# A change to a kernel

A Trainium2 kernel in raw Bass. Each change is traced through the code before it is run; then its result is given, and at the end why.

## The inputs

From the reference program:

~~~python
kernel_name = 'mk_xattn_seq_d1_seqx_r2_0a49e6'
~~~

The reference program's inputs, by name, type and shape:

~~~text
x: float32 [8, 1024, 512]
ctx_1024: float32 [8, 64, 512]
L0_xattn_wq: float32 [512, 512]
L0_xattn_wk: float32 [512, 512]
L0_xattn_wv: float32 [512, 512]
L0_xattn_bq: float32 [512]
L0_xattn_bk: float32 [512]
L0_xattn_bv: float32 [512]
L0_xattn_wo: float32 [512, 512]
L0_xattn_bo: float32 [512]
L0_xattn_ln1_g: float32 [512]
L0_xattn_ln1_b: float32 [512]
L0_xattn_ln2_g: float32 [512]
L0_xattn_ln2_b: float32 [512]
L0_xattn_w1: float32 [512, 2048]
L0_xattn_b1: float32 [2048]
L0_xattn_w2: float32 [2048, 512]
L0_xattn_b2: float32 [512]
~~~

## The kernel

This version passes the check below. Parts that the changes do not touch are left out, as marked.

~~~python
from contextlib import ExitStack
import numpy as np
import concourse.bass as bass
from concourse import mybir
F32 = mybir.dt.float32
F16 = mybir.dt.float16
BF16 = mybir.dt.bfloat16
I32 = mybir.dt.int32
ALU = mybir.AluOpType
ACT = mybir.ActivationFunctionType
AX_X = mybir.AxisListType.X
AX_XY = mybir.AxisListType.XY
P = 128
D = 512
KT = D // P
HEADS = 16
HD = D // HEADS
GH = P // HD
BATCH = 8
SQ = 1024
SC = 64
NCTX = BATCH * SC
FF = 2048
NJ = FF // P
CHUNK = 512
TT = CHUNK // P
HALF = CHUNK // 2
NCHUNK = BATCH * SQ // CHUNK
# ... lines 29 to 31 left out
TINY = 1e-18
# ... lines 33 to 37 left out
PLAN = {
# ... lines 39 to 44 left out
    23: [("V", 0), ("V", 1)], 24: [("V", 2), ("V", 3)],
    25: [("O", 0), ("O", 1), ("G", 0), ("O", 2), ("G", 1), ("D", 0), ("O", 3), ("G", 2), ("D", 1),
         ("G", 3), ("D", 2), ("D", 3)],
    27: [("N", 0), ("N", 1), ("N", 2), ("N", 3)],
# ... lines 49 to 71 stand in the diff
    eng.wait_ge(sem, value)
def cross_attention_block(nc, x, context, wq, wk, wv, bq, bk, bv, wo, bo,
# ... lines 74 to 77 left out
    with ExitStack() as ctx:
        def sb(name, shape, dt):
            return ctx.enter_context(nc.sbuf_tensor(name, shape, dt))
        def sem(name):
            return ctx.enter_context(nc.semaphore(name))
        wq_hi, wq_lo = (sb(n, [P, KT, D], F16) for n in ("wq_hi", "wq_lo"))
        wo_hi, wo_lo = (sb(n, [P, KT, D], F16) for n in ("wo_hi", "wo_lo"))
        PIECE = KT * D
        N1, N2 = FF // D, NJ // KT
# ... lines 87 to 91 left out
        w1_raw = [w2_all[:, :].bitcast(F32)[:, n * PIECE:(n + 1) * PIECE].rearrange("p (k n) -> p k n", k=KT)
                  for n in range(N1)]
        early = [w1_all[:, n * PIECE:(n + 1) * PIECE].rearrange("p (k n) -> p k n", k=KT) for n in range(6)]
        wk_hi, wk_lo, wv_hi, wv_lo, ctxT_hi, ctxT_lo = early
        early_f32 = w1_all[:, 6 * PIECE:].bitcast(F32)
        bv_row = early_f32[:, 0:D]
# ... lines 98 to 109 left out
        q_full = [carve(CHUNK) for _ in range(2)]
# ... lines 111 to 129 left out
        ctx_raw, wk_raw, wv_raw, wq_raw, wo_raw = (raw(raw_at, n) for n in range(5))
        unused = arena[:, gelu_at + PIECE:gelu_at + PIECE + PIECE // 2].bitcast(BF16)
# ... lines 132 to 136 left out
        aT_hi, aT_lo = act_T[:, 0], act_T[:, 1]
        qT_words = sb("qT", [P, 2 * KT * CHUNK], F16)
        qT = qT_words[:, :].rearrange("p (a k n) -> p a k n", a=2, k=KT)
        phl = qT_words[:, :].rearrange("p (t a n) -> p t a n", t=2, a=2)
        qT_hi, qT_lo = qT[:, 0], qT[:, 1]
# ... lines 142 to 148 stand in the diff
        v_sb = sb("v_sb", [P, 2, BATCH, D], F16)
        bo_row = sb("bo_row", [P, D], F32)
        b2_row = sb("b2_row", [P, D], F32)
# ... lines 152 to 154 left out
        W2_ORDER = (2, 3, 0, 1)
        NV = 6 * KT + NJ
        vec_rows = sb("vec_rows", [NV, P], F32)
        cols = sb("cols", [P, NV], F32)
        BQ, BK, G1, B1LN, G2, B2LN, B1F = (KT * n for n in range(7))
        bqp = sb("bqp", [P, KT], F32)
        bkp = sb("bkp", [P, KT], F32)
# ... lines 162 to 181 stand in the diff
        mv = sb("mv", [P, 2 * TT, 2], F32)
        ve = sb("ve", [P, 2 * TT], F32)
# ... lines 184 to 187 left out
        def col(n):
            return scales[:, n:n + 1]
        ff2_ps = ctx.enter_context(nc.psum_tensor("ff2_ps", [P, TT, D], F32))
# ... lines 191 to 200 stand in the diff
        vecs_loaded = sem("vecs_loaded")
        bv_loaded = sem("bv_loaded")
# ... lines 203 to 205 left out
        cols_ps = sem("cols_ps")
        cols_set = sem("cols_set")
# ... lines 208 to 218 stand in the diff
        conv_lo = sem("conv_lo")
        kv_ps = sem("kv_ps")
        wv_scaled = sem("wv_scaled")
        wv_out = sem("wv_out")
        kv_full_set, kv_hi, kv_out = (sem(n) for n in ("kv_full_set", "kv_hi", "kv_out"))
        v_biased = sem("v_biased")
        v_moved = sem("v_moved")
# ... lines 226 to 232 left out
        (t_ps, q_ps, s_ps, v_ps, o_ps, h_ps, ff1_done, ff2_done) = (sem(n) for n in (
            "t_ps", "q_ps", "s_ps", "v_ps", "o_ps", "h_ps", "ff1_done", "ff2_done"))
# ... lines 235 to 239 left out
        t_hi, t_lo, q_out, q_hi, q_lo, s_max, s_sub, e_set, s_sum, s_rec, p_norm = (sem(n) for n in (
            "t_hi", "t_lo", "q_out", "q_hi", "q_lo", "s_max", "s_sub", "e_set", "s_sum", "s_rec", "p_norm"))
# ... lines 242 to 249 left out
        CONV_K = convert_pieces(wk_raw, lambda k: col(AK), wk_hi, wk_lo)
        CONV_Q = convert_pieces(wq_raw, lambda k: gs1[:, k:k + 1], wq_hi, wq_lo)
# ... lines 252 to 259 left out
        CONV_FIRST = len(conversions)
        for piece, n in ((convert_w2, 0), (convert_w1, 1), (convert_w1, 2), (convert_w2, 1), (convert_w1, 3),
                         (convert_w2, 2), (convert_w2, 3)):
# ... lines 263 to 270 stand in the diff
                elif position < 7:
                    n = [2 * position - 5, 2 * position - 4]
                else:
                    n = [position + 2]
# ... lines 275 to 292 left out
        def _(sp):
            sp.dma_start(ctx_raw, ctx_rows).then_inc(ctx_loaded, 16)
            sp.dma_start(wk_raw, wk.rearrange("(k p) n -> p k n", p=P)).then_inc(w_loaded[W_K], 16)
            row = 0
            for v in (bq, bk, ln1_g, ln1_b, ln2_g, ln2_b, b1):
# ... lines 298 to 308 stand in the diff
                for q in range(GH):
                    for e in range(2):
                        at = (8 * s + 2 * q + e) * HD
                        sp.dma_start(wo_raw[q * HD:(q + 1) * HD, 2 * s + e], wo[at:at + HD, :]
                                     ).then_inc(w_loaded[W_O], 16)
# ... lines 314 to 321 left out
            def move_values(n, batches):
                even, odd = slice(batches.start, batches.stop, 2), slice(batches.start + 1, batches.stop, 2)
                sp.wait_ge(kv_out, KT + batches.stop // 2)
                for a in range(2):
                    for half in (slice(0, SC), slice(SC, P)):
                        sp.dma_start(v_sb[half, a, odd, :], v_sb[SC:P, a, even, :]).then_inc(v_moved, 16)
# ... lines 328 to 335 stand in the diff
                sp.dma_start_transpose(pT_blocks[t],
                                       prob_halves(c, t).rearrange("p a n -> p (a n)")).then_inc(z_moved[t], 16)
            def load_x(c, t):
                sp.wait_ge(x1_set, 4 * c + t + 1)
                sp.dma_start(x_sb[:, t], x_tiles[4 * c + (TT + t)]).then_inc(x_loaded[t], 16)
            def move_norm(c, n, into, moved):
                t = n % TT
                sp.wait_ge(n_lo, 8 * c + (n - 7))
                sp.sem_inc(moves_begun, 1)
                sp.dma_start_transpose(into[:, :, :, t * P:(t + 1) * P].rearrange("p a k n -> p (a k) n"),
                                       norm_hl[:, t].rearrange("p a n -> p (a n)")).then_inc(moved[t], 16)
            def slot(c, par, attn, ff, batch):
# ... lines 348 to 356 stand in the diff
                        sp.wait_ge(conv_lo, len(conversions))
                    for t in range(TT):
# ... lines 359 to 376 left out
        def _(pool):
# ... lines 378 to 383 left out
                                    base=0, pattern=[[0, HEADS // 2], [-1, SC]], channel_multiplier=1).then_inc(const_set, 1)
            def rstd_of(c, n):
# ... lines 386 to 400 stand in the diff
            def values_low(n):
# ... lines 402 to 410 stand in the diff
                    for a in range(2):
                        keys = kT_sb[:, a, :, bass.ds(batch * SC, SC)]
                        nc.gpsimd.tensor_tensor(
                            kblk[:, a], keys.unsqueeze(2).to_broadcast([P, KT, 2, SC]),
                            mask_k[:, :].unsqueeze(1).unsqueeze(3).to_broadcast([P, KT, 2, SC]),
                            ALU.mult).then_inc(blk_set, 1)
# ... lines 417 to 424 left out
                def normalise(t):
                    pool.wait_ge(s_rec, 4 * c + t + 1)
                    pr = probs[t].rearrange("p (h k) -> p h k", k=SC)
                    nc.gpsimd.tensor_tensor(pr, pr, rsum[:, t, :].unsqueeze(2).to_broadcast([P, HEADS, SC]),
                                            ALU.mult).then_inc(p_norm, 1)
                def add_b2():
                    pool.wait_ge(ln_out, 8 * c)
                    for t in range(TT):
                        nc.gpsimd.tensor_tensor(x1[1 - par][:, t], x1[1 - par][:, t], b2_row[:, :], ALU.add
                                                ).then_inc(x1b_set, 1)
                if not attn:
# ... lines 436 to 449 stand in the diff
                else:
                    if batch is not None:
                        pool.wait_ge(v_ps, 4 * c)
                        pool.wait_ge(q_ps, 4 * c + 1)
# ... lines 454 to 467 left out
        def _(act):
# ... lines 469 to 475 stand in the diff
                    if n == conv_w1[piece] - KT and piece >= N1 // 2:
                        act.wait_ge(conv_lo, conv_w2[piece - N1 // 2])
                nc.scalar.activation(hi, src, ACT.Copy, scale=scale).then_inc(conv_hi, 1)
# ... lines 479 to 508 stand in the diff
                    done, into, hi = (t_ps, t_hi, aT_hi) if kind == "T" else (h_ps, h_hi, hT[par][:, 0])
                    act.wait_ge(done, 4 * c + t + 1)
                    nc.scalar.activation(hi[:, :, t * P:(t + 1) * P], bank.rearrange("p (k n) -> p k n", k=KT),
                                         ACT.Copy).then_inc(into, 1)
                elif kind in "GA":
                    ahead, n = (0, TT + t) if kind == "G" else (1, t)
                    if ahead and isinstance(c, int) and c == NCHUNK - 1:
# ... lines 516 to 522 stand in the diff
                    act.wait_ge(q_ps, 4 * c + t + 1)
# ... lines 524 to 531 stand in the diff
                    nc.scalar.activation(probs[t], probs[t], ACT.Exp, scale=col(CE)).then_inc(e_set, 1)
                elif kind == "Z":
                    act.wait_ge(p_norm, 4 * c + t + 1)
                    if t < 2:
                        act.wait_ge(s_ps, 4 * c + TT)
                        wait(act, z_moved[t], 16 * c)
# ... lines 538 to 547 left out
            def values_full(n):
                act.wait_ge(kv_ps, KT + n + 1)
                act.wait_ge(kv_out, KT + n - 1)
                nc.scalar.activation(kv_full[n % 2], ff1_ps[:, n % 2, :], ACT.Copy, scale=col(CV)
                                     ).then_inc(kv_full_set, 1)
# ... lines 553 to 571 stand in the diff
                    if first and 2 * g == BIAS_COLUMNS_AT:
                        bias_rows(1, D, bias_rows_sb)
                    if ff and g < NJ:
# ... lines 575 to 577 left out
                        else:
                            wait(act, g_lo, NJ * c + (-NJ))
                        nc.scalar.activation(gelu_full[g % 2], ff1_ps[:, g % 2, :], ACT.Gelu,
                                             bias=b1p[:, g:g + 1], scale=col(C1)).then_inc(g_full, 1)
                    for position in (2 * g, 2 * g + 1):
# ... lines 583 to 598 stand in the diff
            links = [0]
            def link(ins):
                links[0] += 1
                ins.then_inc(chain, 1)
                dve.wait_ge(chain, links[0])
# ... lines 604 to 608 left out
            for h in range(GH):
                last = nc.vector.memset(mask_k[HD * h:HD * (h + 1), h % 2:h % 2 + 1], 1.0)
# ... lines 611 to 644 left out
            def maximum_rows(n):
                w = widths[n]
                dve.wait_ge(rows_ps[n], 1)
                link(nc.vector.reduce_max(row_max[0:w, n:n + 1], turned[n], AX_X))
                nc.vector.tensor_scalar(on_diagonal[0:w, n, 0:w], ident[0:w, 0:w], row_max[0:w, n:n + 1], None,
                                        ALU.mult).then_inc(diagonal_set[n], 1)
# ... lines 651 to 653 left out
            def absmax(n, src, axis=AX_X, done=None):
                nc.vector.tensor_reduce(maxima[:, n:n + 1], src, axis, ALU.max, apply_absolute_value=True
                                        ).then_inc(done or chain, 1)
                links[0] += done is None
            dve.wait_ge(ctx_loaded, 16)
            absmax(MC, ctx_raw, AX_XY)
            dve.wait_ge(w_loaded[W_K], 16)
            absmax(MK, wk_raw, AX_XY)
            dve.wait_ge(cols_ps, 1)
            nc.vector.tensor_copy(cols[:, :], at_ps[:, 0, 0:NV]).then_inc(cols_set, 1)
# ... lines 664 to 674 stand in the diff
                return power[:, first:(first if last is None else last) + 1]
            def r(first, last=None):
                return inverse[:, first:(first if last is None else last) + 1]
            def gm(first, last=None):
                return gmax[:, first:(first if last is None else last) + 1]
            def sc(first, last=None):
                return scales[:, first:(first if last is None else last) + 1]
            def times(out, *terms):
                src, *rest = terms
                if len(rest) == 1:
                    link(nc.vector.tensor_scalar(out, src, rest[0], None, ALU.mult))
                else:
                    link(nc.vector.tensor_scalar(out, src, rest[0], rest[1], ALU.mult, ALU.mult))
            def powers(first, last):
                link(nc.vector.tensor_scalar(a(first, last).bitcast(I32), bounds(first, last).bitcast(I32),
                                             0x7F800000, None, ALU.bitwise_and))
# ... lines 691 to 706 stand in the diff
                dve.wait_ge(ctx_hi, k + 1)
# ... lines 708 to 715 stand in the diff
            def first_stats(t):
# ... lines 717 to 725 stand in the diff
                times(sc(AQ), r(LQ), 2.0 ** 13)
                times(gs1[:, :], cols[:, G1:G1 + KT], col(AQ))
                times(sc(SQY), r(LBQ), 2.0 ** 14)
# ... lines 729 to 769 stand in the diff
                low(aT_lo[:, :, rows], at_ps[:, t % 2, :].rearrange("p (k n) -> p k n", k=KT), 1.0,
                    aT_hi[:, :, rows], t_lo)
                if t < 2:
                    norm_apply(c, t + 2, x_sb[:, t + 2])
            T_step(0, 0)
            T_step(0, 1)
            for n in range(CONV_K, CONV_Q):
# ... lines 777 to 791 stand in the diff
                        w2_scales()
                for n in conversions_at(c, position):
                    convert(n)
            def slot(c, par, attn, ff, batch):
                last = isinstance(c, int) and c == NCHUNK - 1
                def step(kind, t):
                    bank = at_ps[:, t % 2, :]
# ... lines 799 to 888 left out
        def _(pe):
            def triple(out_ap, pairs):
                last, n = None, 3 * len(pairs)
                i = 0
                for (s_hi, s_lo), (m_hi, m_lo) in pairs:
                    for s, m in ((s_hi, m_hi), (s_hi, m_lo), (s_lo, m_hi)):
                        last = nc.tensor.matmul(out_ap, s, m, start=(i == 0), stop=(i == n - 1))
                        i += 1
                return last
            pe.wait_ge(const_set, 1)
            pe.wait_ge(ctx_loaded, 16)
            for k in range(KT):
                for n in range(KT):
                    last = nc.tensor.transpose(ff2_ps[:, k, n * P:(n + 1) * P], ctx_raw[:, n, k * P:(k + 1) * P],
                                               ident[:, :])
            last.then_inc(ctxT_ps, 1)
            pe.wait_ge(vecs_loaded, 7 * 16)
            nc.tensor.transpose(at_ps[:, 0, 0:NV], vec_rows[:, :], ident[0:NV, 0:NV]).then_inc(cols_ps, 1)
# ... lines 907 to 914 stand in the diff
                nc.tensor.matmul(spread[n], ones[0:widths[n], :], on_diagonal[0:widths[n], n, 0:widths[n]],
                                 start=True, stop=True).then_inc(gmax_ps[n], 1)
            def bias_rows(n, ln_b, weight):
                quarter = P // KT
                for k in range(KT):
                    for m in range(KT):
                        w = weight(k, m)
                        last = nc.tensor.matmul(bias_bank[n][m * quarter:(m + 1) * quarter, 0:w.shape[-1]],
                                                cols[:, ln_b + k:ln_b + k + 1].to_broadcast([P, quarter]), w,
                                                start=(k == 0), stop=(k == KT - 1))
                last.then_inc(bias_rows_ps[n], 1)
            def bias_columns(n, width, rows):
                pe.wait_ge(bias_rows_set[n], 1)
                for b in range(width // P):
                    last = nc.tensor.transpose(bias_cols[n][:, b * P:(b + 1) * P], rows[:, b * P:(b + 1) * P],
                                               ident[:, :])
                last.then_inc(biases_ps[n], 1)
            pe.wait_ge(cols_set, 1)
            maximum_rows(0)
# ... lines 934 to 940 stand in the diff
                                               ident[:, :])
                last.then_inc(done, 1)
            def T_step(c, t):
                pe.wait_ge(ln_out, 8 * c + t + 1)
                if t < 2:
                    wait(pe, h_lo, 4 * c + (t - 1))
# ... lines 947 to 979 stand in the diff
                def step(kind, t):
                    bank = at_ps[:, t % 2, :]
                    rows = slice(t * P, (t + 1) * P)
                    if kind == "T":
# ... lines 984 to 993 stand in the diff
                            pe.wait_ge(q_out, 4 * c + (t - 1))
                        triple(bank, [((wq_hi[:, k, rows], wq_lo[:, k, rows]), (aT_hi[:, k], aT_lo[:, k]))
                                      for k in range(KT)]).then_inc(q_ps, 1)
                    elif kind == "S":
# ... lines 998 to 1005 left out
                        for g in range(KT):
                            for i, (s, a) in enumerate(((0, 0), (0, 1), (1, 0))):
                                for e in range(2):
                                    half = slice(SC * e, SC * (e + 1))
                                    last = nc.tensor.matmul(halves(c, t)[:, e, g * P:(g + 1) * P], qT[half, s, g, rows],
# ... lines 1011 to 1041 left out
                    elif kind == "H":
# ... lines 1043 to 1047 left out
                        transposes(xhat[:, t % 2, :], bank, h_ps)
                old = hT[1 - par]
                for g in range(GROUPS):
# ... lines 1051 to 1060 stand in the diff
                            pe.wait_ge(conv_lo, conv_w1[g // KT])
                        if g == 0 and isinstance(c, int) and c == 1:
# ... lines 1063 to 1070 left out
                        cut = slice(g % KT * P, (g % KT + 1) * P)
# ... lines 1072 to 1119 left out
~~~

## The check

Each version is built for the chip and then run in the instruction-level simulator with its race detector on. The run must end, and the outputs must be finite and agree with the reference within bounds. A version can fail by a data race, a semaphore race, a deadlock, NaN or inf, wrong values, a read of memory that it has not written, or a refusal by the build. The simulator fills memory that was never written with NaN and refuses most reads of bytes that still belong to an earlier tile.

## Change 1, to the kernel above

~~~diff
--- before.py
+++ after.py
@@ -49,23 +49,26 @@
     29: [("A", 0), ("A", 1), ("C", 0), ("A", 2)], 30: [("C", 1), ("A", 3), ("C", 2)], 31: [("C", 3)],
 }
 PLAN_FIRST = {
-    0: [("Q", 0)], 1: [("Q", 1)], 2: [("Q", 2)], 3: [("Q", 3)],
-    4: [("S", 0)], 5: [("W", 2)], 6: [("S", 1), ("E", 0), ("U", 0)], 7: [("W", 3)],
-    8: [("S", 2), ("E", 1), ("U", 1)], 9: [("S", 3), ("E", 2), ("U", 2)], 10: [("E", 3), ("U", 3)],
-    12: [("Z", 0), ("L", 0)], 13: [("Z", 1), ("L", 1)], 14: [("Z", 2), ("L", 2)], 15: [("Z", 3), ("L", 3)],
-    16: [("V", 0), ("V", 1)], 17: [("V", 2), ("V", 3)],
+    0: [("Q", 0), ("Q", 1)], 2: [("Q", 2)], 3: [("Q", 3)],
+    4: [("S", 0), ("S", 1)], 5: [("E", 0)], 6: [("U", 0), ("S", 2), ("E", 1)],
+    7: [("W", 0), ("X", 0), ("Y", 0), ("U", 1)], 8: [("S", 3), ("E", 2), ("Z", 0), ("L", 0)],
+    9: [("W", 1), ("U", 2), ("E", 3)], 10: [("X", 1), ("U", 3), ("Z", 1), ("L", 1)],
+    11: [("W", 2), ("X", 2)], 12: [("Z", 2), ("L", 2)], 13: [("W", 3), ("Z", 3), ("L", 3)],
+    14: [("Y", 1)], 15: [("Y", 2)], 16: [("X", 3), ("Y", 3)],
+    17: [("V", 0), ("V", 1)], 18: [("V", 2), ("V", 3)],
     19: [("O", 0)], 20: [("O", 1)], 21: [("O", 2)], 22: [("O", 3)],
     23: [("H", 0)], 24: [("H", 1)], 25: [("H", 2)], 26: [("H", 3)],
     27: [("N", 0), ("N", 1)], 28: [("N", 2), ("N", 3)],
     29: [("A", 0), ("A", 1), ("C", 0), ("A", 2)], 30: [("C", 1), ("A", 3), ("C", 2)], 31: [("C", 3)],
 }
-W1_SUMS_AT = (0, 1, 2)
-W2_SUMS_AT = (3, 4, 20, 21)
+W1_SUMS_AT = (0, 2, 4, 6)
+W2_SUMS_AT = (19, 20, 21, 22)
 BIAS_ROWS_AT, BIAS_COLUMNS_AT = 10, 12
-SCALES_AT = 14
-REDUCE_AT = {2: (12, 14), 3: (24, 26)}
-CONV_FROM = 15
-W2_SCALES_AT = 26
+FF_BIAS_AT, SCALES_AT = 13, 16
+REDUCE_AT = {2: (0, 0), 3: (14, 16), 4: (22, 24)}
+CONV_AT = {13: (0, 1, 2, 3), 17: (4, 5), 18: (6, 7)}
+VALUES_AT = 3
+W2_SCALES_AT = 25
 def wait(eng, sem, value):
     if isinstance(value, int) and value <= 0:
         return
@@ -142,7 +145,7 @@
         phl_spare = norm_hl[:, :, :, :].rearrange("p (u v) a n -> p u (v a n)", u=2).rearrange(
             "p u (a n) -> p u a n", a=2)
         def spare(c, t):
-            return t >= 2
+            return t >= 2 and isinstance(c, int) and c == 0
         def prob_halves(c, t):
             return phl_spare[:, t - 2] if spare(c, t) else phl[:, t % 2]
         kT_sb = sb("kT_sb", [P, 2, KT, NCTX], F16)
@@ -162,20 +165,20 @@
         b1p = sb("b1p", [P, NJ], F32)
         gs1 = sb("gs1", [P, KT], F32)
         gs2 = sb("gs2", [P, KT], F32)
-        MC, MK, MV, MBK, MBV, MQ, MG1, MBQ, MO, MG2, MB1, M1 = range(12)
+        MC, MK, MBK, MG1, MG2, MQ, MBQ, MV, MO, MBV, MB1, M1 = range(12)
         M2 = M1 + N1
-        ROUNDS = (slice(MC, MQ), slice(MQ, MO), slice(MO, M2), slice(M2, M2 + N2))
+        ROUNDS = (slice(MC, MQ), slice(MQ, MV), slice(MV, MB1), slice(MB1, M2), slice(M2, M2 + N2))
         maxima = sb("maxima", [P, M2 + N2], F32)
         gmax = sb("gmax", [P, M2 + N2], F32)
-        row_max = sb("row_max", [P, 4], F32)
-        on_diagonal = sb("on_diagonal", [P, 4, 8], F32)
+        row_max = sb("row_max", [P, 5], F32)
+        on_diagonal = sb("on_diagonal", [P, 5, 8], F32)
         ones = sb("ones", [P, P], F32)
-        LC, LK, LV, LBK, LBV, LQ, LBQ, L1, LO, LBG, L2 = range(11)
+        LC, LK, LBK, LQ, LBQ, LV, LO, LBV, L1, LBG, L2 = range(11)
         bound = sb("bound", [P, 11], F32)
         power = sb("power", [P, 11], F32)
         inverse = sb("inverse", [P, 11], F32)
         tmp = sb("tmp", [P, 2], F32)
-        AC, AK, AV, SK, SV, CK, CV, AQ, SQY, CQ, CE, A1, AO, SG, C1, CO, A2, C2 = range(18)
+        AC, AK, SK, CK, AQ, SQY, CQ, CE, AV, AO, SV, CV, CO, A1, SG, C1, A2, C2 = range(18)
         scales = sb("scales", [P, 18], F32)
         minus_half = sb("minus_half", [P, 1], F32)
         stats = sb("stats", [P, 2 * TT, 6], F32)
@@ -191,10 +194,11 @@
         ff1_ps = ctx.enter_context(nc.psum_tensor("ff1_ps", [P, 2, CHUNK], F32))
         at_ps = ctx.enter_context(nc.psum_tensor("at_ps", [P, 2, CHUNK], F32))
         widths = [r.stop - r.start for r in ROUNDS]
-        turned = [(at_ps[:, 0, :] if n < 2 else ff2_ps[:, 3, :])[0:w, P:2 * P] for n, w in enumerate(widths)]
-        spread = [(at_ps[:, 0, :] if n < 2 else ff2_ps[:, 3, :])[:, 2 * P:2 * P + w] for n, w in enumerate(widths)]
-        bias_bank = (at_ps[:, 1, :], ff1_ps[:, 0, :])
-        bias_cols = (at_ps[:, 0, :], ff1_ps[:, 1, :])
+        round_bank = (at_ps[:, 0, :], ff2_ps[:, 3, :], ff2_ps[:, 3, :], ff2_ps[:, 2, :], ff2_ps[:, 3, :])
+        turned = [bank[0:w, P:2 * P] for bank, w in zip(round_bank, widths)]
+        spread = [bank[:, 2 * P:2 * P + w] for bank, w in zip(round_bank, widths)]
+        bias_bank = (at_ps[:, 1, :], ff2_ps[:, 2, :])
+        bias_cols = (at_ps[:, 0, :], ff2_ps[:, 3, :])
         w_loaded = [sem(f"w_loaded{n}") for n in range(4 + N1 + N2)]
         W_K, W_V, W_Q, W_O, W_1, W_2 = 0, 1, 2, 3, 4, 4 + N1
         ctx_loaded = sem("ctx_loaded")
@@ -208,11 +212,12 @@
         ctxT_ps = sem("ctxT_ps")
         bias_rows_ps, bias_rows_set, biases_ps = ([sem(f"{n}{i}") for i in range(2)] for n in (
             "bias_rows_ps", "bias_rows_set", "biases_ps"))
-        max_ready, scales_ready, rows_ps, diagonal_set, gmax_ps = ([sem(f"{n}{i}") for i in range(4)] for n in (
+        max_ready, scales_ready, rows_ps, diagonal_set, gmax_ps = ([sem(f"{n}{i}") for i in range(5)] for n in (
             "max_ready", "scales_ready", "rows_ps", "diagonal_set", "gmax_ps"))
         sums_ready = sem("sums_ready")
         kv_scales_ready = sem("kv_scales_ready")
         chain = sem("chain")
+        table_set = sem("table_set")
         pool_chain = sem("pool_chain")
         ctx_hi, ctx_lo = sem("ctx_hi"), sem("ctx_lo")
         conv_hi = sem("conv_hi")
@@ -263,8 +268,7 @@
             piece(n)
         def conversions_at(c, position):
             if isinstance(c, int) and c == 0:
-                n = position - CONV_FROM
-                return [CONV_Q + n] if 0 <= n < CONV_FIRST - CONV_Q else []
+                return [CONV_Q + n for n in CONV_AT.get(position, ())]
             if isinstance(c, int) and c == 1:
                 if position < 4:
                     n = [position - 1] if position else []
@@ -298,11 +302,11 @@
                 n = v.shape[0] // P
                 sp.dma_start(vec_rows[row:row + n, :], v.rearrange("(k p) -> k p", p=P)).then_inc(vecs_loaded, 16)
                 row += n
-            sp.dma_start(wv_raw, wv.rearrange("(k p) n -> p k n", p=P)).then_inc(w_loaded[W_V], 16)
-            sp.dma_start(bv_row, bv.rearrange("(a n) -> a n", a=1).to_broadcast([P, D])).then_inc(bv_loaded, 16)
             sp.dma_start(wq_raw, wq.rearrange("(k p) n -> p k n", p=P)).then_inc(w_loaded[W_Q], 16)
             for t in range(TT):
                 sp.dma_start(x_sb[:, t], x_tiles[t]).then_inc(x_loaded[t], 16)
+            sp.dma_start(wv_raw, wv.rearrange("(k p) n -> p k n", p=P)).then_inc(w_loaded[W_V], 16)
+            sp.dma_start(bv_row, bv.rearrange("(a n) -> a n", a=1).to_broadcast([P, D])).then_inc(bv_loaded, 16)
             for v, dst in ((bo, bo_row[:, :]), (b2, b2_row[:, :])):
                 sp.dma_start(dst, v.rearrange("(a n) -> a n", a=1).to_broadcast([P, D])).then_inc(rows_loaded, 16)
             for s in range(2):
@@ -328,8 +332,6 @@
                 sp.wait_ge(v_moved, (6 * n + 4) * 16)
                 for a in range(2):
                     sp.dma_start(v_sb[SC:P, a, even, :], v_sb[0:SC, a, even, :]).then_inc(v_moved, 16)
-            move_values(0, slice(0, 2))
-            move_values(1, slice(2, BATCH))
             def move_probs(c, t):
                 sp.wait_ge(z_lo, 4 * c + t + 1)
                 sp.sem_inc(moves_begun, 1)
@@ -348,9 +350,12 @@
                 first = isinstance(c, int) and c == 0
                 loads = attn and not (isinstance(c, int) and c == NCHUNK - 1)
                 if attn:
+                    if first:
+                        move_values(0, slice(0, 2))
                     for t in range(TT):
                         move_probs(c, t)
-                    if isinstance(c, int) and c == 0:
+                    if first:
+                        move_values(1, slice(2, BATCH))
                         for n in W2_ORDER[2:]:
                             load_w2(n)
                     if isinstance(c, int) and c == 1:
@@ -386,15 +391,15 @@
                 pool.wait_ge(ln_ve, 8 * c + n + 1)
                 nc.gpsimd.tensor_tensor(rstd[:, n:n + 1], ve[:, n:n + 1], minus_half[:, :], ALU.pow
                                         ).then_inc(ln_rstd, 1)
-            for k in range(KT):
-                pool.wait_ge(wv_scaled, k + 1)
-                nc.gpsimd.tensor_tensor(wv_lo[:, k], wv_raw[:, k], wv_hi[:, k], ALU.subtract).then_inc(wv_out, 1)
+            for n in range(2):
+                rstd_of(0, n)
             pool.wait_ge(const_dve, 1)
             for m in range(KT):
                 pool.wait_ge(kv_hi, m + 1)
                 nc.gpsimd.tensor_tensor(kT_sb[:, 1, m], kv_full[m % 2], kT_sb[:, 0, m], ALU.subtract
                                         ).then_inc(kv_out, 1)
-                rstd_of(0, m)
+                if m < 2:
+                    rstd_of(0, 2 + m)
             def values_bias(n):
                 pool.wait_ge(kv_full_set, KT + n + 1)
                 nc.gpsimd.tensor_tensor(kv_full[n % 2], kv_full[n % 2], bv_row, ALU.add).then_inc(v_biased, 1)
@@ -402,9 +407,6 @@
                 pool.wait_ge(kv_hi, KT + n + 1)
                 nc.gpsimd.tensor_tensor(v_sb[:, 1, 2 * n], kv_full[n % 2], v_sb[:, 0, 2 * n], ALU.subtract
                                         ).then_inc(kv_out, 1)
-            for n in range(2):
-                values_bias(n)
-                values_low(n)
             def slot(c, par, attn, ff, batch):
                 first = isinstance(c, int) and c == 0
                 def key_blocks():
@@ -436,14 +438,21 @@
                     add_b2()
                     return
                 if first:
+                    pool.wait_ge(kv_out, KT)
                     key_blocks()
+                    for k in range(KT):
+                        pool.wait_ge(wv_scaled, k + 1)
+                        nc.gpsimd.tensor_tensor(wv_lo[:, k], wv_raw[:, k], wv_hi[:, k], ALU.subtract
+                                                ).then_inc(wv_out, 1)
+                    values_bias(0)
+                    values_low(0)
+                    for t in range(TT):
+                        normalise(t)
+                    for n in range(1, KT):
+                        values_bias(n)
+                        values_low(n)
                     pool.wait_ge(v_moved, 6 * 16)
                     batch_values()
-                    for n in range(2, KT):
-                        values_bias(n)
-                        values_low(n)
-                    for t in range(TT):
-                        normalise(t)
                     pool.wait_ge(v_moved, 12 * 16)
                     pool.wait_ge(rows_loaded, 2 * 16)
                     add_bo()
@@ -469,7 +478,7 @@
             def convert(n):
                 src, scale, hi, lo = conversions[n]
                 if n == CONV_FIRST:
-                    act.wait_ge(scales_ready[3], 1)
+                    act.wait_ge(scales_ready[4], 1)
                 for piece in range(N2):
                     if n == conv_w2[piece] - KT:
                         act.wait_ge(conv_lo, conv_w1[piece])
@@ -479,30 +488,37 @@
             def magnitudes(n, sums_before):
                 act.wait_ge(w_loaded[n], HEADS * 16 if n == W_O else 16)
                 wait(act, sums_ready, sums_before)
-                src, column = ((wo_raw, MO) if n == W_O else (w1_raw[n - W_1], M1 + n - W_1) if n < W_2 else
+                src, column = ((wq_raw, MQ) if n == W_Q else (wv_raw, MV) if n == W_V else (wo_raw, MO) if n == W_O else (w1_raw[n - W_1], M1 + n - W_1) if n < W_2 else
                                (w2_raw[n - W_2], M2 + n - W_2))
                 nc.scalar.activation(unused, src.rearrange("p k n -> p (k n)"), ACT.Abs,
                                      accum_out=maxima[:, column:column + 1]).then_inc(sums_ready, 1)
             def bias_rows(n, width, into):
                 act.wait_ge(bias_rows_ps[n], 1)
                 nc.scalar.activation(into, bias_bank[n][:, 0:width], ACT.Copy).then_inc(bias_rows_set[n], 1)
+            act.wait_ge(chain, 3)
+            nc.scalar.activation(unused[:, 0:1], minus_half[:, :], ACT.Copy).then_inc(table_set, 1)
+            act.wait_ge(table_set, 1)
+            magnitudes(W_Q, 0)
             act.wait_ge(ctxT_ps, 1)
             act.wait_ge(scales_ready[0], 1)
             for k in range(KT):
                 nc.scalar.activation(ctxT_hi[:, k], ctxT_banks[k], ACT.Copy, scale=col(AC)).then_inc(ctx_hi, 1)
                 convert(k)
-            bias_rows(0, P, q_full[0][:, 0:P])
-            for k in range(KT):
-                nc.scalar.activation(wv_hi[:, k], wv_raw[:, k], ACT.Copy, scale=col(AV))
-                nc.scalar.activation(wv_raw[:, k], wv_raw[:, k], ACT.Copy, scale=col(AV)).then_inc(wv_scaled, 1)
+                if k == 1:
+                    bias_rows(0, P, q_full[0][:, 0:P])
             act.wait_ge(kv_scales_ready, 1)
-            for m in range(KT):
+            def keys_out(m):
                 act.wait_ge(kv_ps, m + 1)
                 if m >= 2:
                     act.wait_ge(kv_out, m - 1)
                 for into, done in ((kv_full[m % 2], kv_full_set), (kT_sb[:, 0, m], kv_hi)):
                     nc.scalar.activation(into, ff1_ps[:, m % 2, :], ACT.Identity,
                                          bias=bkp[:, m:m + 1], scale=col(CK)).then_inc(done, 1)
+            def values_scaled():
+                act.wait_ge(scales_ready[2], 1)
+                for k in range(KT):
+                    nc.scalar.activation(wv_hi[:, k], wv_raw[:, k], ACT.Copy, scale=col(AV))
+                    nc.scalar.activation(wv_raw[:, k], wv_raw[:, k], ACT.Copy, scale=col(AV)).then_inc(wv_scaled, 1)
             def step(c, par, kind, t):
                 bank = at_ps[:, t % 2, :]
                 if kind in "TH":
@@ -516,7 +532,7 @@
                         return
                     act.wait_ge(ln_out, 8 * c + (8 * ahead + n + 1))
                     wait(act, q_moved[t] if kind == "G" else h_moved[t], 16 * c)
-                    if kind == "G" or isinstance(c, int) and c == 0:
+                    if isinstance(c, int) and c == 0:
                         act.wait_ge(z_moved[2 + t // 2], 16 * c + 16)
                     nc.scalar.activation(norm_hl[:, t, 0], xhat[:, t % 2], ACT.Copy).then_inc(n_hi, 1)
                 elif kind == "Q":
@@ -524,8 +540,9 @@
                     wait(act, q_lo, 4 * c + (t - 1))
                     nc.scalar.activation(q_full[t % 2], bank, ACT.Identity, bias=bqp[:, t:t + 1],
                                          scale=col(CQ)).then_inc(q_out, 1)
-                elif kind == "W":
+                elif kind == "X":
                     values_full(t)
+                elif kind == "Y":
                     values_high(t)
                 elif kind == "E":
                     act.wait_ge(s_sub, 4 * c + t + 1)
@@ -553,19 +570,19 @@
             def values_high(n):
                 act.wait_ge(v_biased, n + 1)
                 nc.scalar.activation(v_sb[:, 0, 2 * n], kv_full[n % 2], ACT.Copy).then_inc(kv_hi, 1)
+            keys_out(0)
+            keys_out(1)
             step(0, 0, "T", 0)
             step(0, 0, "T", 1)
-            values_full(0)
+            keys_out(2)
             act.wait_ge(scales_ready[1], 1)
             for n in range(CONV_K, CONV_Q):
                 convert(n)
-            values_high(0)
             step(0, 0, "T", 2)
-            values_full(1)
             step(0, 0, "T", 3)
-            values_high(1)
-            magnitudes(W_O, 0)
-            magnitudes(W_1, 1)
+            keys_out(3)
+            magnitudes(W_V, 1)
+            magnitudes(W_O, 2)
             def slot(c, par, attn, ff, batch):
                 first = isinstance(c, int) and c == 0
                 for g in range(GROUPS):
@@ -583,16 +600,18 @@
                         if attn:
                             for kind, t in plan(c, position):
                                 step(c, par, kind, t)
-                        if first and position == CONV_FROM:
-                            act.wait_ge(scales_ready[2], 1)
+                        if first and position == SCALES_AT + 1:
+                            act.wait_ge(scales_ready[3], 1)
                         for n in conversions_at(c, position):
                             convert(n)
                         if first and position in W1_SUMS_AT:
-                            n = W1_SUMS_AT.index(position) + 1
-                            magnitudes(W_1 + n, n + 1)
+                            n = W1_SUMS_AT.index(position)
+                            magnitudes(W_1 + n, n + 3)
                         if first and position in W2_SUMS_AT:
                             n = W2_SUMS_AT.index(position)
-                            magnitudes(W_2 + W2_ORDER[n], N1 + n + 1)
+                            magnitudes(W_2 + W2_ORDER[n], N1 + n + 3)
+                        if first and position == VALUES_AT:
+                            values_scaled()
             slots(act, slot, loads=True)
         @block.vector
         def _(dve):
@@ -664,11 +683,7 @@
             dve.wait_ge(cols_set, 1)
             absmax(MG1, cols[:, G1:G1 + KT])
             absmax(MBK, cols[:, BK:BK + KT])
-            absmax(MG2, cols[:, G2:G2 + KT])
-            dve.wait_ge(w_loaded[W_V], 16)
-            absmax(MV, wv_raw, AX_XY)
-            dve.wait_ge(bv_loaded, 16)
-            absmax(MBV, bv_row, done=max_ready[0])
+            absmax(MG2, cols[:, G2:G2 + KT], done=max_ready[0])
             def bounds(first, last=None):
                 return bound[:, first:(first if last is None else last) + 1]
             def a(first, last=None):
@@ -691,16 +706,15 @@
                 link(nc.vector.reciprocal(r(first, last), a(first, last)))
             maximum_rows(0)
             maxima_everywhere(0)
-            link(nc.vector.tensor_scalar(bounds(LC, LV), gm(MC, MV), TINY, None, ALU.max))
-            times(tmp[:, :], bounds(LK, LV), bounds(LC), float(D))
-            link(nc.vector.tensor_tensor(bounds(LBK, LBV), tmp[:, :], gm(MBK, MBV), ALU.add))
-            powers(LC, LBV)
-            nc.vector.tensor_scalar(sc(AC, AV), r(LC, LV), 2.0 ** 13, None, ALU.mult).then_inc(scales_ready[0], 1)
+            link(nc.vector.tensor_scalar(bounds(LC, LK), gm(MC, MK), TINY, None, ALU.max))
+            times(tmp[:, 0:1], bounds(LK), bounds(LC), float(D))
+            link(nc.vector.tensor_tensor(bounds(LBK), tmp[:, 0:1], gm(MBK), ALU.add))
+            powers(LC, LBK)
+            nc.vector.tensor_scalar(sc(AC, AK), r(LC, LK), 2.0 ** 13, None, ALU.mult).then_inc(scales_ready[0], 1)
             dve.wait_ge(scales_ready[0], 1)
-            times(sc(SK, SV), r(LBK, LBV), 2.0 ** 14)
-            times(tmp[:, :], r(LBK, LBV), a(LC), 2.0 ** -12)
-            link(nc.vector.tensor_tensor(sc(CK, CV), tmp[:, :], a(LK, LV), ALU.mult))
-            times(bv_row, bv_row, col(SV))
+            times(sc(SK), r(LBK), 2.0 ** 14)
+            times(tmp[:, 0:1], r(LBK), a(LC), 2.0 ** -12)
+            link(nc.vector.tensor_tensor(sc(CK), tmp[:, 0:1], a(LK), ALU.mult))
             nc.vector.tensor_scalar(bkp[:, :], cols[:, BK:BK + KT], col(SK), None, ALU.mult
                                     ).then_inc(kv_scales_ready, 1)
             for k in range(KT):
@@ -708,8 +722,6 @@
                 low(ctxT_lo[:, k], ctxT_banks[k], col(AC), ctxT_hi[:, k], ctx_lo)
                 convert(k)
             def query_bias():
-                dve.wait_ge(w_loaded[W_Q], 16)
-                absmax(MQ, wq_raw, AX_XY)
                 dve.wait_ge(biases_ps[0], 1)
                 link(nc.vector.tensor_tensor(bqp[:, :], bias_cols[0][:, 0:P:P // KT], cols[:, BQ:BQ + KT], ALU.add))
                 absmax(MBQ, bqp[:, :], done=max_ready[1])
@@ -717,9 +729,8 @@
                 dve.wait_ge(x_loaded[t], 16)
                 norm_stats(0, t, x_sb[:, t])
             def query_scales():
-                maximum_rows(1)
                 maxima_everywhere(1)
-                link(nc.vector.tensor_scalar(gm(MQ, MG1), gm(MQ, MG1), TINY, None, ALU.max))
+                link(nc.vector.tensor_scalar(gm(MG1, MQ), gm(MG1, MQ), TINY, None, ALU.max))
                 times(bounds(LQ), gm(MQ), gm(MG1))
                 link(nc.vector.scalar_tensor_tensor(bounds(LBQ), bounds(LQ), LN_BOUND, gm(MBQ), ALU.mult, ALU.add))
                 powers(LQ, LBQ)
@@ -729,41 +740,53 @@
                 times(sc(CQ), r(LBQ), a(LQ), 2.0 ** -9)
                 times(sc(CE), a(LBQ), a(LBK), 2.0 ** -28 * float(HD) ** -0.5)
                 nc.vector.tensor_scalar(bqp[:, :], bqp[:, :], col(SQY), None, ALU.mult).then_inc(scales_ready[1], 1)
+            def value_scales():
+                link(nc.vector.tensor_scalar(bounds(LV, LO), gm(MV, MO), TINY, None, ALU.max))
+                times(tmp[:, 0:1], bounds(LV), bounds(LC), float(P))
+                link(nc.vector.tensor_tensor(bounds(LBV), tmp[:, 0:1], gm(MBV), ALU.add))
+                powers(LV, LBV)
+                times(sc(AV, AO), r(LV, LO), 2.0 ** 13)
+                times(sc(SV), r(LBV), 2.0 ** 14)
+                times(tmp[:, 0:1], r(LBV), a(LC), 2.0 ** -12)
+                link(nc.vector.tensor_tensor(sc(CV), tmp[:, 0:1], a(LV), ALU.mult))
+                times(sc(CO), a(LBV), a(LO), 2.0 ** -27)
+                nc.vector.tensor_scalar(bv_row, bv_row, col(SV), None, ALU.mult).then_inc(scales_ready[2], 1)
+                dve.wait_ge(scales_ready[2], 1)
+            for t in range(2):
+                first_stats(t)
             query_bias()
-            for t in range(TT):
+            maximum_rows(1)
+            for t in range(2, TT):
                 first_stats(t)
-            query_scales()
             for t in range(2):
                 norm_apply(0, t, x_sb[:, t])
+            query_scales()
             def feed_forward_bias():
                 dve.wait_ge(biases_ps[1], 1)
                 link(nc.vector.tensor_tensor(
                     b1p[:, :].rearrange("p (n b) -> p b n", b=KT),
                     bias_cols[1].rearrange("p (b n r) -> p b n r", b=KT, n=N1)[:, :, :, 0],
                     cols[:, B1F:B1F + NJ].rearrange("p (n b) -> p b n", b=KT), ALU.add))
-                absmax(MB1, b1p[:, :], done=max_ready[2])
+                absmax(MB1, b1p[:, :], done=max_ready[3])
             def feed_forward_scales():
                 link(nc.vector.reduce_max(tmp[:, 0:1], gm(M1, M2 - 1), AX_X))
                 link(nc.vector.tensor_scalar(tmp[:, 0:1], tmp[:, 0:1], TINY, None, ALU.max))
                 link(nc.vector.tensor_scalar(tmp[:, 1:2], gm(MG2), TINY, None, ALU.max))
-                link(nc.vector.tensor_scalar(bounds(LO), gm(MO), TINY, None, ALU.max))
                 times(bounds(L1), tmp[:, 0:1], tmp[:, 1:2])
                 link(nc.vector.scalar_tensor_tensor(bounds(LBG), bounds(L1), LN_BOUND, gm(MB1), ALU.mult, ALU.add))
                 powers(L1, LBG)
-                times(sc(A1, AO), r(L1, LO), 2.0 ** 13)
+                times(sc(A1), r(L1), 2.0 ** 13)
                 times(gs2[:, :], cols[:, G2:G2 + KT], col(A1))
                 times(sc(SG), r(LBG), 2.0 ** 14)
-                times(sc(C1), a(L1), 2.0 ** -23)
-                nc.vector.tensor_scalar(sc(CO), a(LBV), a(LO), 2.0 ** -27, ALU.mult, ALU.mult
-                                        ).then_inc(scales_ready[2], 1)
-                dve.wait_ge(scales_ready[2], 1)
+                nc.vector.tensor_scalar(sc(C1), a(L1), 2.0 ** -23, None, ALU.mult).then_inc(scales_ready[3], 1)
+                dve.wait_ge(scales_ready[3], 1)
             def w2_scales():
                 link(nc.vector.reduce_max(bounds(L2), gm(M2, M2 + N2 - 1), AX_X))
                 link(nc.vector.tensor_scalar(bounds(L2), bounds(L2), TINY, None, ALU.max))
                 powers(L2, L2)
                 times(sc(C2), a(LBG), a(L2), 2.0 ** -27)
-                nc.vector.tensor_scalar(sc(A2), r(L2), 2.0 ** 13, None, ALU.mult).then_inc(scales_ready[3], 1)
-                dve.wait_ge(scales_ready[3], 1)
+                nc.vector.tensor_scalar(sc(A2), r(L2), 2.0 ** 13, None, ALU.mult).then_inc(scales_ready[4], 1)
+                dve.wait_ge(scales_ready[4], 1)
             def T_step(c, t):
                 dve.wait_ge(t_hi, 4 * c + t + 1)
                 rows = slice(t * P, (t + 1) * P)
@@ -777,15 +800,19 @@
                 convert(n)
             T_step(0, 2)
             T_step(0, 3)
+            dve.wait_ge(bv_loaded, 16)
+            absmax(MBV, bv_row, done=max_ready[2])
             def aside(c, position):
                 if isinstance(c, int) and c == 0:
-                    if position == BIAS_COLUMNS_AT:
+                    if position == FF_BIAS_AT:
                         feed_forward_bias()
                     for n, (rows_at, spread_at) in REDUCE_AT.items():
                         if position == rows_at:
                             maximum_rows(n)
                         if position == spread_at:
                             maxima_everywhere(n)
+                    if position == 0:
+                        value_scales()
                     if position == SCALES_AT:
                         feed_forward_scales()
                     if position == W2_SCALES_AT:
@@ -907,8 +934,7 @@
             def maximum_rows(n):
                 if n < len(ROUNDS) - 1:
                     pe.wait_ge(max_ready[n], 1)
-                if n >= 2:
-                    pe.wait_ge(sums_ready, N1 + 1 if n == 2 else N1 + N2 + 1)
+                wait(pe, sums_ready, (0, 1, 3, N1 + 3, N1 + N2 + 3)[n])
                 nc.tensor.transpose(turned[n], maxima[:, ROUNDS[n]], ident[:, :]).then_inc(rows_ps[n], 1)
             def maxima_everywhere(n):
                 pe.wait_ge(diagonal_set[n], 1)
@@ -934,7 +960,6 @@
             maxima_everywhere(0)
             pe.wait_ge(w_loaded[W_Q], 16)
             bias_rows(0, B1LN, lambda k, m: wq_raw[:, k, m * P:(m + 1) * P])
-            bias_columns(0, P, q_full[0])
             def transposes(source, bank, done):
                 for k in range(KT):
                     last = nc.tensor.transpose(bank[:, k * P:(k + 1) * P], source[:, k * P:(k + 1) * P],
@@ -947,33 +972,43 @@
                 else:
                     pe.wait_ge(t_lo, 4 * c + (t - 1))
                 transposes(xhat[:, t % 2, :], at_ps[:, t % 2, :], t_ps)
-            pe.wait_ge(ctx_lo, KT)
-            pe.wait_ge(conv_lo, CONV_K)
-            for m in range(KT):
-                if m >= 2:
-                    pe.wait_ge(kv_hi, m - 1)
+            def term(out_ap, k, stationary, moving):
+                for i, (s, m) in enumerate(((0, 0), (0, 1), (1, 0))):
+                    last = nc.tensor.matmul(out_ap, stationary[s], moving[m], start=(k == 0 and i == 0),
+                                            stop=(k == KT - 1 and i == 2))
+                return last
+            def keys(k, m):
                 cut = slice(m * P, (m + 1) * P)
-                triple(ff1_ps[:, m % 2, :], [((wk_hi[:, k, cut], wk_lo[:, k, cut]), (ctxT_hi[:, k], ctxT_lo[:, k]))
-                                             for k in range(KT)]).then_inc(kv_ps, 1)
-                if m == 0:
-                    maximum_rows(1)
-                elif m == 1:
+                return term(ff1_ps[:, m % 2, :], k, (wk_hi[:, k, cut], wk_lo[:, k, cut]), (ctxT_hi[:, k], ctxT_lo[:, k]))
+            for k in range(KT):
+                pe.wait_ge(ctx_lo, k + 1)
+                pe.wait_ge(conv_lo, k + 1)
+                for m in range(2):
+                    last = keys(k, m)
+                    if k == KT - 1:
+                        last.then_inc(kv_ps, 1)
+                if k == 1:
+                    bias_columns(0, P, q_full[0])
+            maximum_rows(1)
+            for m in range(2, KT):
+                pe.wait_ge(kv_hi, m - 1)
+                for k in range(KT):
+                    last = keys(k, m)
+                last.then_inc(kv_ps, 1)
+                if m == 2:
                     maxima_everywhere(1)
-            for t in range(2):
-                T_step(0, t)
-            pe.wait_ge(wv_out, KT)
+                for t in (2 * m - 4, 2 * m - 3):
+                    T_step(0, t)
             def values(n):
                 if n < 2:
                     pe.wait_ge(kv_hi, KT - 1 + n)
                 else:
                     pe.wait_ge(kv_full_set, KT + n - 1)
+                if n == 0:
+                    pe.wait_ge(wv_out, KT)
                 cut = slice(n * P, (n + 1) * P)
                 triple(ff1_ps[:, n % 2, :], [((ctxT_hi[:, k, cut], ctxT_lo[:, k, cut]), (wv_hi[:, k], wv_lo[:, k]))
                                              for k in range(KT)]).then_inc(kv_ps, 1)
-            for t in range(2, TT):
-                values(t - 2)
-                T_step(0, t)
-            pe.wait_ge(conv_lo, CONV_Q)
             pe.wait_ge(const_set, 2)
             pe.wait_ge(const_dve, 1)
             def slot(c, par, attn, ff, batch):
@@ -984,10 +1019,19 @@
                         T_step(c, t)
                     elif kind == "W":
                         values(t)
+                    elif kind == "Q" and c == 0 and t < 2:
+                        if t == 0:
+                            pe.wait_ge(t_lo, 4)
+                            for k in range(KT):
+                                pe.wait_ge(conv_lo, CONV_K + k + 1)
+                                for m in range(2):
+                                    cut = slice(m * P, (m + 1) * P)
+                                    last = term(at_ps[:, m, :], k, (wq_hi[:, k, cut], wq_lo[:, k, cut]),
+                                                (aT_hi[:, k], aT_lo[:, k]))
+                                    if k == KT - 1:
+                                        last.then_inc(q_ps, 1)
                     elif kind == "Q":
-                        if t == 0 and isinstance(c, int) and c == 0:
-                            pe.wait_ge(t_lo, 4)
-                        elif t == 0:
+                        if t == 0:
                             for n in range(TT):
                                 pe.wait_ge(q_moved[n], 16 * c)
                         elif t >= 2:
@@ -1051,10 +1095,8 @@
                     if isinstance(c, int) and c == 0 and 2 * g == BIAS_ROWS_AT:
                         for n in range(N1):
                             pe.wait_ge(w_loaded[W_1 + n], 16)
-                        pe.wait_ge(kv_full_set, KT + 3)
                         bias_rows(1, B2LN, lambda k, m: w1_raw[m][:, k])
                     if isinstance(c, int) and c == 0 and 2 * g == BIAS_COLUMNS_AT:
-                        pe.wait_ge(kv_full_set, KT + 4)
                         bias_columns(1, D, bias_rows_sb)
                     if ff and g < NJ:
                         if g % KT == 0 and isinstance(c, int) and c == 1:
~~~

### Trace

1. Hunks in order.
 - Plan: `PLAN_FIRST` respaced; W on PE is now split from ACT steps X and Y. New tables `FF_BIAS_AT`, `CONV_AT`, `VALUES_AT`.
 - `spare` is true only at c == 0.
 - Maxima, bounds and scales are renumbered; there are five reduction rounds instead of four.
 - `round_bank`, `bias_bank[1]`, `bias_cols[1]`: rounds 1 to 4 and the second bias move to ff2_ps banks 2 and 3.
 - Semaphore lists grow to 5; `table_set` is added.
 - SP: wv and bv load later; `move_values` moves into slot 0.
 - Pool: `wv_lo`, value bias and value low work move into slot 0.
 - ACT: |wq| and |wv| sums, `keys_out`, `values_scaled`.
 - DVE: `value_scales` at position 0.
 - PE: keys interleaved by k, Q0/Q1 interleaved, two `kv_full_set` waits removed.

2. Renumbering. Round 0 is columns 0..4 (MC, MK, MBK, MG1, MG2), all DVE, the last incrementing `max_ready[0]`. Round 1 is 5, 6: MQ by ACT (sums 1), MBQ by DVE. Round 2 is 7..9: MV, MO, MBV (sums 3). Round 3 is MB1 and four W1 columns (sums N1 + 3 = 7). Round 4 is four W2 columns (11). PE's `wait(pe, sums_ready, (0, 1, 3, N1 + 3, N1 + N2 + 3)[n])` matches. ACT's `sums_before` runs 0, 1, 2, then n+3 = 3..6, then 7..10, so each wait names one state. `on_diagonal` width 8 covers the widest round, 5.

3. Are the slices right? `bounds(LC, LK)` is 0..1, `powers(LC, LBK)` 0..2, `powers(LQ, LBQ)` 3..4, `powers(LV, LBV)` 5..7, `powers(L1, LBG)` 8..9. `sc(AV, AO)` is 8..9 from `r(LV, LO)` 5..6. `gm(MG1, MQ)` clamps 3..5, so MG2 is clamped as well, harmlessly. All two-wide or one-wide pairs agree.

4. Could `float(P)` in `value_scales` underestimate the bound, overflowing fp16? MV is now an `accum_out` sum of |wv| over a partition's 2048 elements. A value is at most max|ctx| times the sum over 128 partitions, at most 128 times the largest partition sum. `float(P)` is right. MQ also becomes a sum, which for one partition is at least its maximum, so LQ only grows. The hi/lo pairs lose several bits at the low end; with fp16 lo parts still reaching down to 2^-24 the loss stays small.

5. Start-up order on PE and ACT. ACT k = 0, 1 emits `ctx_hi` 1, 2, then waits `bias_rows_ps[0]`, which PE issues before its key loop. PE at k = 1 waits `bias_rows_set[0]`, just issued. DVE finishes its loop, then `query_bias` gets `biases_ps[0]`. PE `maximum_rows(1)` needs `max_ready[1]` and sums 1; both come. No cycle.

6. Continue: PE m = 2 waits `kv_hi` 1 (bank 0 read by both activations, as `kv_hi` is on the second), then `maxima_everywhere(1)` and T 0, 1. ACT's `keys_out(2)` needs `kv_ps` 3, issued before T 0. PE m = 3 waits `kv_hi` 2. T 2, 3 wait `t_lo` 1, 2. Pool gives rstd 0, 1 at once and 2, 3 after m = 0, 1. DVE's `norm_apply(0, t + 2)` follows. ACT's `keys_out(3)` waits `kv_out` 2. It drains.

7. at_ps reuse: does T 0 overwrite bank 0 while DVE reads `bias_cols[0]`? T 0 waits `ln_out` 1, which DVE emits after the linked read in `query_bias`. Bank 1 was read by ACT before `bias_rows_set[0]`, on which PE waited. Round 1 in ff2_ps bank 3 follows PE's wait `ctx_lo` 4, after which the context transposes there are no longer needed.

8. Values chain in slot 0. ACT position 3 scales wv after `scales_ready[2]`, from DVE position 0 (round 2 at 0/0, sums 3 and `max_ready[2]` already due). Pool: key blocks, four `wv_lo`, then `values_bias(0)` on `kv_full_set` 5 from X0 at 7. PE W0 waits `wv_out` 4. Y0 waits `v_biased` 1. Pool's `values_low(0)` makes `kv_out` 5.

9. Middle and last trips: X1 (10) waits `kv_out` 4; X2 (11) waits 5; W2 waits `kv_full_set` 5, W3 waits 6. Pool normalises all four (s_rec from U by position 10), letting Z3 run at 13; then bias 1, Y1 (14), low 1 gives 6; bias 2, Y2 (15); X3 (16) waits 6; bias 3, Y3. No cycle, and `kv_full[n % 2]` is reused only after the low half of n-2.

10. SP: `move_values(0)` waits `kv_out` 5, then four `move_probs`, then `move_values(1)` waits 8. ACT's Z needs no SP move from batch 1. Pool waits `v_moved` 96 after producing 8, so batch 1 may proceed independently; the two W2 loads follow and reach ACT at 21, 22. PE's round 4 at 22 waits 11 sums; no ACT step printed for 19 to 22 needs PE's O.

11. Conversions: at 17, w1 piece 0 may overwrite context or key weights in `w1_all`. ACT passed X3 at 16, whose `kv_ps` 8 means all values matmuls finished. DVE's lo writes follow `conv_hi`. ACT waits `scales_ready[3]` at 17 = `SCALES_AT + 1`. The wo conversions at 13 have AO from `scales_ready[2]`.

12. Second bias: `bias_rows(1, ...)` at 10 now writes ff2_ps bank 2 without the old waits, which guarded ff1_ps. Could DVE still be reading scores of S3 there? `halves(c, t)` is defined in lines left out, so its bank is not shown; this cannot be settled and is not counted as found. Bank 3 at 12 is past round 2. Round 3 in bank 2 waits `max_ready[3]`, after ACT evacuated the rows.

13. `spare` false for c > 0 sends t = 2, 3 to `phl[:, t % 2]`. G no longer waits `z_moved[2 + t // 2]`, consistent since norm_hl is no longer used then. The ordering of the second use of each phl half falls in unprinted lines of step Z.

14. `elif kind == "Q" and c == 0 and t < 2` lacks the `isinstance` used elsewhere. With a symbolic c its truth depends on the builder's `==`, which the Trainium skill does not state. For integer 0 the branch is sound: `t_lo` 4 frees both at_ps banks, the groups sit in different banks, and `conv_lo` CONV_K + k + 1 guards each piece. Each group starts at k = 0 and stops at k = 3.

15. Early `unused` writes and the longer life of `wv_raw` rest on hidden carve offsets. The warm-up Copy reads `minus_half` after `chain` 3, with its writer unprinted.

16. Weighing: every printed chain of counts closes without a cycle or a mis-sliced scale. The riskiest new access is PE's `bias_rows(1)` into bank 2; its reuse by round 3 closes with `pe.wait_ge(max_ready[n], 1)`, while the S3 side and the bare `c == 0` remain the doubts. The forecast is that the version passes, with a data race as the likeliest alternative.

Verdict before the run: it passes the check (chance of passing: 62 in 100).

### Result

The version failed with a semaphore race.

~~~text
SemaphoreRace: SP (I-113) increments semaphore 168:v_moved from 96 to 112 and is not ordered after Pool (I-625)'s wait for it >= 96, which can be met by SP (I-98) (incremented it to 80), SP (I-99) (incremented it to 96) and also by SP (I-99) (incremented it to 96) and this update: on hardware the wait may pass after either.
~~~

## Trying a fix

The message concerns one count of `v_moved`. `move_values(0, ...)` issues four DMAs, waits for 64, then issues SP I-98 and I-99, which reach 80 and 96. SP I-113, from 96 to 112, is the first DMA of `move_values(1, ...)`. Its start waits only for `kv_out` 8. Formerly Pool waited for `v_moved` 96 before the later `values_low` calls that produce 8, so the wait came first. The change puts that wait (I-625) after `for n in range(1, KT)`; step 10 wrongly called this independence harmless. I-113 is now ordered neither after the wait nor after both counted completions, and could stand in for I-99 while data is still moving. SP must see 96 before batch 1. A wait there protects every waiter for 96 and keeps Pool's new order.

~~~diff
--- before.py
+++ after.py
@@ -356,4 +356,5 @@
                         move_probs(c, t)
                     if first:
+                        sp.wait_ge(v_moved, 6 * 16)
                         move_values(1, slice(2, BATCH))
                         for n in W2_ORDER[2:]:
~~~

Six DMAs of 16 give exactly 96, all issued earlier by SP, so the new wait needs nothing from Pool and cannot close a cycle. I-113 then follows both increments that Pool's wait counted, and the inner wait for 160 keeps its arithmetic. The remaining risk is a second fault hidden so far: the reuse of the phl halves for c > 0, or the second bias in ff2_ps bank 2, both resting on unprinted lines. Chance of passing: 75 in 100.

The patched version passed the check.

The run confirms that one SP wait clears the race without a deadlock; on a chip the patched version was not run. The patch cures the fault. "SP must see 96 before batch 1" is too strong: Pool's wait for 96, placed before `for n in range(1, KT)`, would also order the seventh move. The patch gives up the overlap of batch 0's last two moves with batch 1's first ones.

## Why change 1 failed

For a wait for at least a count, a later increment is safe when it is ordered after the wait or after the increments counted. The original kernel had the first order. The Trainium skill's DMA page gives the harm: each engine posts its own +1, so a later DMA's early increments can fill an earlier one's count. A chip could let Pool pass before the even batch's values reach partitions `SC:P`.

The trace in hindsight. Step 10 went wrong: it looked only for a cycle and took for granted that just the first six moves could reach 96. The lines `sp.wait_ge(kv_out, KT + batches.stop // 2)` and `sp.wait_ge(v_moved, (6 * n + 4) * 16)` show that SP is released at `kv_out` 8 without ever waiting for 96. The removed Pool order, wait first and `for n in range(2, KT)` afterwards, showed what had kept the seventh move out.

Step 16 repeats the slip: "every printed chain of counts closes without a cycle" says nothing about which increments can meet a wait. Its fallback of a data race also named the wrong class. The lines doubted in steps 12 and 14 stand unchanged in the patched version, which passed. The recounted numbers of steps 2, 3, 8 and 9 hold.

To carry over. When a change moves a wait on a semaphore shared by several DMAs past the instructions that release the next DMA on it, check that every increment beyond the waited value is still ordered after that wait or after the increments it counts, not merely that the count is reached.
